# A change to a kernel

A Trainium2 kernel in raw Bass. Each change is traced through the code before it is run; then its result is given, and at the end why.

## The inputs

From the reference program:

~~~python
kernel_name = 'mk_adj_ffn_d1_adj_r2_904bc1'
~~~

The reference program's inputs, by name, type and shape:

~~~text
x: float32 [128, 128, 128]
adj: bool [128, 128, 128]
L0_gnn_W: float32 [128, 128]
L0_gnn_att_src: float32 [1, 4, 1, 32]
L0_gnn_att_dst: float32 [1, 4, 1, 32]
L0_ffn_ln1_w: float32 [128]
L0_ffn_ln2_w: float32 [128]
L0_ffn_wq: float32 [128, 128]
L0_ffn_wk: float32 [64, 128]
L0_ffn_wv: float32 [64, 128]
L0_ffn_wo: float32 [128, 128]
L0_ffn_router_w: float32 [8, 128]
L0_ffn_w1: float32 [8, 341, 128]
L0_ffn_w2: float32 [8, 128, 341]
L0_ffn_w3: float32 [8, 341, 128]
~~~

## The kernel

This version passes the check below. Parts that the changes do not touch are left out, as marked.

~~~python
from contextlib import ExitStack
import numpy as np
import concourse.bass as bass
from concourse import mybir
from concourse.alu_op_type import AluOpType as ALU
F32 = mybir.dt.float32
BF16 = mybir.dt.bfloat16
U8 = mybir.dt.uint8
U32 = mybir.dt.uint32
I32 = mybir.dt.int32
ACT = mybir.ActivationFunctionType
AX = mybir.AxisListType
B, L, C = 128, 128, 128
NH, HD = 4, 32
NE, HID = 8, 341
GB = 4
NG = B // GB
GW, HW = HD + 2, HD + 1
SKEW = HD - 1
HC = [(0, 128), (128, 128), (256, HID - 256)]
ROW = C + 2
REGION = B + 1
NT = 2 * B + NE
TOK = B * L
BIG = float(2.0 ** 100)
RING = 8
EPS_LN, EPS_RMS, EPS_TOP = 1e-5, 1e-6, 1e-9
ROUTE = 28
ORDER = """T.yT G.xn G.h A.hN G.p1.0 T.wo A.q T.ms A.k A.kr A.v A.kk G.o1.0 T.f A.s2.0 G.p1.1 T.lg A.o2.0
G.v1.0 G.o1.1 G.p1.2 G.v1.1 A.s2.1 T.rank A.v2.0 G.o1.2 G.p1.3 A.o2.1 G.v1.2 A.s2.2 G.o1.3
A.v2.1 A.o2.2 A.s2.3 G.v1.3 N.nx A.v2.2 M.na A.o2.3 T.sc A.v2.3""".split()
def tables():
# ... lines 33 to 37 left out
    cos, sin = np.tile(cos, (NH, 1)), np.tile(sin, (NH, 1))
# ... lines 39 to 46 left out
    small[:, 3 * NE + 1:] = p[:, None] + first.reshape(1, -1) - GB * L
    return {"rope": rope.reshape(128, 4 * L), "ident": np.eye(128, dtype=np.float32),
            "causal": np.where(np.tril(np.ones((L, L), bool)), 0.0, -BIG).astype(np.float32),
            "before": (p[:, None] < p[None]).astype(np.float32), "small": small,
            "tileno": np.arange(NT, dtype=np.float32)[None]}
def gnn_moe_block(nc, x, adj, W, WT, att_src, att_dst, ln1, ln2, wq, wqr, wk, wkr, wv, wo, router,
                  w1, w3, w2, rope_h, ident_h, causal_h, before_h, small_h, tileno_h, out):
    ctx = ExitStack()
    with ctx:
        def sb(name, shape, dt=F32):
            return ctx.enter_context(nc.sbuf_tensor(name, shape, dt))
        def sem(name):
            return ctx.enter_context(nc.semaphore(name))
        def two(name, shape, dt=F32):
            return [sb(f"{name}{i}", shape, dt) for i in range(2)]
        def dram(name, shape):
            return nc.dram_tensor(name, shape, F32, kind="Internal").ap()
        routed = dram("routed", [(NE * REGION + NE) * L, ROW])
        parts = dram("parts", [2 * TOK + 2 * NE * L, C])
        base_d = dram("base_d", [TOK, C])
        ident = sb("ident", [128, 128])
        identb = sb("identb", [128, 128], BF16)
        tmp_f = sb("tmp_f", [128, 2, 128])
        causal = sb("causal", [128, 128], BF16)
        before = sb("before", [128, 128], BF16)
        onesb = sb("onesb", [128, 128], BF16)
        rope = sb("rope", [128, 4, L])
        small = sb("small", [128, 3 * NE + 1 + 2 * GB])
        expno, region0, partno = small[:, 0:NE], small[:, NE:2 * NE], small[:, 2 * NE:2 * NE + 1]
        tileno = sb("tileno", [1, NT])
        ln1c = sb("ln1c", [C, 1])
        ln2c = sb("ln2c", [C, 1])
        half = sb("half", [128, 2, GB])
        w_oc = sb("w_oc", [C, C])
        att = sb("att", [C, 2 * NH])
        wh = sb("wh", [C, NH, HD + 1])
        wd = sb("wd", [C, NH, L])
        projw = sb("projw", [C, 4, C])
        wv_s = sb("wv_s", [C, C])
        wo_s = sb("wo_s", [C, C])
        rout = sb("rout", [C, 128])
        w1_s = sb("w1_s", [C, NE, HID])
        w3_s = sb("w3_s", [C, NE, HID])
        w2_s = sb("w2_s", [128, NE, 3, C])
        xs = two("xs", [L, GB, C])
        adj8 = two("adj8", [L, GB, L], U8)
        mask = sb("mask", [L, GB, L], BF16)
        st_g, mv_g = sb("st_g", [L, GB, 6]), sb("mv_g", [L, GB, 2])
        ve_g, rstd = sb("ve_g", [L, GB]), sb("rstd", [L, GB])
        xn, xnT = sb("xn", [L, GB, C]), sb("xnT", [C, GB, L])
        hE = sb("hE", [L, GB, NH * GW + 1])
        tb, ub = sb("tb", [L, NH, L]), two("ub", [L, NH, L])
        nm1 = sb("nm1", [L, GB, NH])
        p1, pT1 = two("p1", [L, NH, L]), two("pT1", [L, NH, L])
        ri1, og = sb("ri1", [L, GB, NH]), sb("og", [L, GB, C])
        x1 = two("x1", [L, GB, C])
        st_a, mv_a = sb("st_a", [L, GB, 6]), sb("mv_a", [L, GB, 2])
        va, rr = sb("va", [L, 2, GB]), sb("rr", [L, 2, GB])
        z, hN, hT = two("z", [L, GB, C]), sb("hN", [L, GB, C]), sb("hT", [C, GB, L])
        qa, qb, qT = sb("qa", [C, GB, L]), sb("qb", [C, GB, L]), sb("qT", [C, GB, L])
        ka, kb, kk = sb("ka", [C, GB, L]), sb("kb", [C, GB, L]), sb("kk", [C, GB, L])
        kbd = sb("kbd", [C, GB, NH, L])
        vE = sb("vE", [L, GB, NH * HW + 2])
        nm2 = sb("nm2", [L, GB, NH])
        p2, pT2 = two("p2", [L, NH, L]), two("pT2", [L, NH, L])
        ri2, y = sb("ri2", [L, GB, NH]), two("y", [L, GB, C])
        yT, x2, sq = sb("yT", [C, GB, L]), sb("x2", [L, GB, C]), sb("sq", [L, GB, C])
        ms, ve_t, r3 = sb("ms", [L, GB]), sb("ve_t", [L, GB]), sb("r3", [L, GB])
        fx = [two(f"fx{k}", [L, GB, ROW]) for k in range(2)]
        fT, bs = sb("fT", [C, GB, L]), two("bs", [L, GB, C])
        lg, mx8, ix8 = sb("lg", [L, GB, NE]), sb("mx8", [L, GB, 8]), sb("ix8", [L, GB, 8], U32)
        ixf, d8, e8 = sb("ixf", [L, 2, GB]), sb("d8", [L, GB, 8]), sb("e8", [L, GB, 8])
        se, s12, den, rden = sb("se", [L, GB]), sb("s12", [L, GB]), sb("den", [L, GB]), sb("rden", [L, GB])
        oh, ohb = sb("oh", [L, 2, GB, NE]), sb("ohb", [L, GB, NE], BF16)
        pos, mp = sb("pos", [L, GB, NE]), sb("mp", [L, 2, GB, NE])
        runc = two("runc", [128, NE])
        dcur = two("dcur", [L, 2 * GB])
        slotf = sb("slotf", [L, 2 * GB])
        slot = two("slot", [L, 2 * GB], I32)
        padx = sb("padx", [L, 2 * NE, ROW])
        cnt, cnti, nti = sb("cnt", [128, NE]), sb("cnti", [128, NE], I32), sb("nti", [128, NE], I32)
        ntf, jump, cum = sb("ntf", [128, NE]), sb("jump", [128, NE]), sb("cum", [128, NE])
        padi = sb("padi", [128, NE], I32)
        ex, tr, ty = two("ex", [1, NT]), two("tr", [1, NT]), sb("ty", [1, NT])
        exi, tri = sb("exi", [1, NT], I32), sb("tri", [1, NT], I32)
        xt = [sb(f"xt{i}", [128, ROW]) for i in range(RING)]
        ys = [sb(f"ys{i}", [128, C]) for i in range(RING)]
        xT, sg, hu, hsT = two("xT", [C, 128]), two("sg", [128, HID]), two("hu", [128, HID]), two("hsT", [128, 3, 128])
        c_in = [[x1[i], z[i], y[i]] for i in range(2)]
        c_s, c_o = [xs[0], xs[1]], [bs[0], bs[1]]
        bank = [ctx.enter_context(nc.psum_tensor(f"bank{i}", [128, 512], F32)) for i in range(8)]
        g0, g1, g2, g3, a0, a1, a3, t2 = bank
        gp = [g0, g1]
        h1_p, h3_p, x_p, hs_p, y_p = [g0, g1], [g2, g3], a0, a1, [a3, t2]
        names = """ld_c ld_w prep0 prep prep_ps half_ ready wscale xl0 xl1 al0 al1
        mask st_g mv_g ve_g rstd xn xnT_ps xnT hp_ps hE P_ps t u m1 e1 pT1_ps pT1 pv1 ri1 og x1
        st_a mv_a va norm_a z hN hT_ps hT proj qa qb qT ka kb kk kd kp vE s_ps m2 e2
        pT2_ps pT2 pv2 ri2 y yT_ps yT wo_ps x2 sq ve_t r3 fx fx1 fT_ps fT lg_ps route e8 onehot
        rank_ps base bst0 bst1 sc0 sc1 padst padsc table
        tab xtr xT h1 h3 htr sg hu hsT yp ys
        ci0 ci1 csum cnt_ cout ost0 ost1 turn_dve turn_pool""".split()
        names += [f"{n}{r}" for n in ("xq", "zs") for r in range(RING)]
        S = {n: sem("s_" + n) for n in names}
        block = ctx.enter_context(nc.Block())
        def heads(ps, at, n):
            a = ps[:, 0:1]
            return bass.AP(a.tensor, a.offset + at, [a.ap[0], [128 + SKEW, NH], [1, n]])
        def late(v, k):
            return not isinstance(v, int) or v >= k
        def phase1(eng, steps):
            def body(g, p, on):
                shifted = {"M": steps(g + 1, 1 - p), "B": steps(g - 1, 1 - p)}
                now = steps(g, p)
                for step in ORDER:
                    stage, name, *j = step.split(".")
                    parts = shifted.get(stage, now)
                    if {"M": "G", "B": "T"}.get(stage, stage) in on and name in parts:
                        parts[name](*map(int, j))
            parts = steps(-1, 1)
            for name in ("nx",):
                if name in parts:
                    parts[name]()
            body(0, 0, "NG")
            body(1, 1, "NGA")
            body(2, 0, "NGAT")
            body(3, 1, "NGAT")
            with eng.Fori(2, NG // 2 - 1) as i:
# ... lines 174 to 179 left out
        NCONST = 17 + 2 * NH
        @block.sync
        def _(sp):
            loads = [(ident[:], ident_h), (tmp_f[:, 0, :], causal_h), (tmp_f[:, 1, :], before_h),
                     (small[:], small_h), (tileno[:], tileno_h), (rope[:].rearrange("p a b -> p (a b)"), rope_h),
                     (ln1c[:], ln1.rearrange("(c a) -> c a", a=1)), (ln2c[:], ln2.rearrange("(c a) -> c a", a=1)),
# ... lines 186 to 211 left out
                def f():
                    t = g - 2
                    sp.wait_ge(S["base"], t + 1)
                    sp.dma_start(base_d[bass.ds(t * GB * L, GB * L), :].rearrange("(b l) c -> l b c", l=L),
                                 bs[p][:]).then_inc(S[f"bst{p}"], 16)
# ... lines 217 to 224 left out
            def load_tile(k, r):
                tile = sp.value_load(tri[0:1, bass.ds(k + r, 1)], min_val=0, max_val=NE * REGION + NE - 1)
                if late(k, RING):
                    sp.wait_ge(S[f"zs{r}"], 16 // RING * k)
                sp.dma_start(xt[r][:], by_tile[bass.ds(tile, 1)].rearrange("a p c -> p (a c)")).then_inc(S[f"xq{r}"], 16)
# ... lines 230 to 240 left out
            def load_parts(g, p):
                if late(g, 2):
                    sp.wait_ge(S["cout"], g - 1)
                for d, s in zip(c_in[p], srcs):
                    sp.dma_start(d[:], s[:, bass.ds(g * GB, GB), :]).then_inc(S[f"ci{p}"], 16)
# ... lines 246 to 251 left out
        def _(pool):
# ... lines 253 to 258 left out
            pool.iota(padx[:, :, C].bitcast(I32), pattern=[[L, 2 * NE]], base=2 * TOK,
                      channel_multiplier=1).then_inc(S["ready"], 1)
            pool.memset(vE[:], 1.0).then_inc(S["ready"], 1)
            pool.memset(kbd[:], 0.0).then_inc(S["ready"], 1)
            pool.wait_ge(S["half_"], 1)
            pool.wait_ge(S["ready"], 4)
            def steps(g, p):
                a, t = g - 1, g - 2
                def nx():
                    n, q = g + 1, 1 - p
                    pool.wait_ge(S[f"al{q}"], (n - q) * 8 + 16)
                    if late(n, 1):
                        pool.wait_ge(S["P_ps"], 4 * n)
                    pool.sem_inc(S["turn_pool"], 1)
                    pool.tensor_scalar(mask[:], adj8[q][:], BIG, -BIG, ALU.mult, ALU.add).then_inc(S["mask"], 1)
                    if late(n, 1):
                        pool.wait_ge(S["xn"], 4 * n)
                    pool.wait_ge(S["ve_g"], n + 1)
                    pool.tensor_tensor(rstd[:], ve_g[:], half[:, 0, :], ALU.pow).then_inc(S["rstd"], 1)
                def na():
                    pool.wait_ge(S["va"], a + 1)
                    if late(a, 1):
                        pool.wait_ge(S["hN"], 4 * a)
                    pool.tensor_tensor(rr[:], va[:], half[:], ALU.pow).then_inc(S["norm_a"], 1)
                def ms_():
                    if late(t, 1):
                        pool.wait_ge(S["fx"], 4 * t)
                        pool.wait_ge(S["fx1"], t)
                    pool.wait_ge(S["ve_t"], t + 1)
                    pool.tensor_tensor(r3[:], ve_t[:], half[:, 0, :], ALU.pow).then_inc(S["r3"], 1)
                    if late(t, 2):
                        pool.wait_ge(S[f"bst{p}"], 8 * (t - p))
                    pool.wait_ge(S["x2"], t + 1)
                    pool.tensor_tensor(bs[p][:], x1[p][:], x2[:], ALU.add).then_inc(S["base"], 1)
                def v1(j):
                    pool.wait_ge(S["og"], 4 * g + j + 1)
                    if j == 0 and late(g, 2):
                        pool.wait_ge(S["hN"], 4 * (g - 1))
                        pool.wait_ge(S["base"], g - 1)
                    pool.tensor_tensor(x1[p][:, j, :], xs[p][:, j, :], og[:, j, :], ALU.add).then_inc(S["x1"], 1)
                def sc():
                    pool.wait_ge(S["route"], ROUTE * t + ROUTE)
                    pool.wait_ge(S["fx1"], t + 1)
                    pool.sem_inc(S["turn_pool"], 1)
                    for k in range(2):
                        for j in range(GB):
                            i = k * GB + j
                            pool.indirect_dma_start(routed, bass.IndirectOffsetOnAxis(slot[p][:, i:i + 1], 0),
                                                    fx[k][p][:, j, :], None).then_inc(S[f"sc{p}"], 16)
# ... lines 308 to 321 left out
        def _(act):
            def steps(g, p):
                a, t = g - 1, g - 2
                def yT_():
                    act.wait_ge(S["yT_ps"], t + 1)
                    if late(t, 1):
                        act.wait_ge(S["wo_ps"], t)
                    act.activation(yT[:].rearrange("c b l -> c (b l)"), t2[:], ACT.Copy).then_inc(S["yT"], 1)
                def xn_():
                    act.wait_ge(S["xnT_ps"], g + 1)
                    if late(g, 1):
                        act.wait_ge(S["P_ps"], 4 * g)
                    act.activation(xnT[:].rearrange("c b l -> c (b l)"), g3[:], ACT.Copy).then_inc(S["xnT"], 1)
                def hN_():
                    act.wait_ge(S["hT_ps"], a + 1)
                    if late(a, 1):
                        act.wait_ge(S["proj"], 5 * a)
                    act.activation(hT[:].rearrange("c b l -> c (b l)"), a3[:], ACT.Copy).then_inc(S["hT"], 1)
                def h():
                    act.wait_ge(S["hp_ps"], g + 1)
                    if late(g, 1):
                        act.wait_ge(S["pv1"], 4 * g)
                        act.wait_ge(S["t"], 4 * g)
                    for i in range(2):
                        act.activation(hE[:, 2 * i:2 * i + 2, 0:NH * GW].rearrange("p b (h w) -> p b h w", w=GW)[:, :, :, 0:HD + 1],
                                       gp[i][:, 0:2 * NH * (HD + 1)].rearrange("p (b h w) -> p b h w", b=2, h=NH),
                                       ACT.Copy).then_inc(S["hE"], 1)
                def v():
                    act.wait_ge(S["proj"], 5 * a + 5)
                    if late(a, 1):
                        act.wait_ge(S["pv2"], 4 * a)
                    act.activation(vE[:, :, 0:NH * HW].rearrange("p b (h w) -> p b h w", w=HW)[:, :, :, 0:HD],
                                   a1[:].rearrange("p (b h w) -> p b h w", b=GB, h=NH), ACT.Copy).then_inc(S["vE"], 1)
                def kk_():
                    act.wait_ge(S["kk"], a + 1)
                    if late(a, 1):
                        act.wait_ge(S["s_ps"], 4 * a)
                    for h in (2, 3):
                        o = slice(h * HD, (h + 1) * HD)
                        act.activation(kbd[o, :, h, :], kk[o, :, :], ACT.Copy).then_inc(S["kp"], 1)
                def wo_():
                    act.wait_ge(S["x2"], t + 1)
                    if late(t, 1):
                        act.wait_ge(S["ve_t"], t)
                        act.wait_ge(S["sq"], t)
                    for j in range(GB):
                        last = act.activation(sq[:, j, :], x2[:, j, :], ACT.Square, accum_out=ms[:, j:j + 1])
                    last.then_inc(S["sq"], 1)
                def f_():
                    act.wait_ge(S["fT_ps"], t + 1)
                    if late(t, 1):
                        act.wait_ge(S["lg_ps"], t)
                    act.activation(fT[:].rearrange("c b l -> c (b l)"), t2[:], ACT.Copy).then_inc(S["fT"], 1)
                    if late(t, 2):
                        act.wait_ge(S[f"sc{p}"], 64 * (t - p))
                    for j in range(GB):
                        last = act.activation(fx[1][p][:, j, 0:C], x2[:, j, :], ACT.Copy, scale=r3[:, j:j + 1])
                    last.then_inc(S["fx1"], 1)
                def lg_():
                    act.wait_ge(S["route"], ROUTE * t + 10)
                    act.activation(e8[:], d8[:], ACT.Exp).then_inc(S["e8"], 1)
                def exp1(j):
                    act.wait_ge(S["m1"], 4 * g + j + 1)
                    if late(g, 1) or j >= 2:
                        act.wait_ge(S["pT1_ps"], 4 * g + j - 1)
                    for h in range(NH):
                        last = act.activation(p1[j % 2][:, h, :], ub[j % 2][:, h, :], ACT.Exp, bias=nm1[:, j, h:h + 1])
                    last.then_inc(S["e1"], 1)
                def exp2(j):
                    act.wait_ge(S["m2"], 4 * a + j + 1)
                    if late(a, 1) or j >= 2:
                        act.wait_ge(S["pT2_ps"], 4 * a + j - 1)
                    for h in range(NH):
                        last = act.activation(p2[j % 2][:, h, :], a0[:, h * L:(h + 1) * L], ACT.Exp, bias=nm2[:, j, h:h + 1])
                    last.then_inc(S["e2"], 1)
                def out1(j):
                    act.wait_ge(S["pT1_ps"], 4 * g + j + 1)
                    if late(g, 1) or j >= 2:
                        act.wait_ge(S["pv1"], 4 * g + j - 1)
                    act.activation(pT1[j % 2][:].rearrange("c b l -> c (b l)"), g2[:], ACT.Copy).then_inc(S["pT1"], 1)
                def out2(j):
                    act.wait_ge(S["pT2_ps"], 4 * a + j + 1)
                    if late(a, 1) or j >= 2:
                        act.wait_ge(S["pv2"], 4 * a + j - 1)
                    act.activation(pT2[j % 2][:].rearrange("c b l -> c (b l)"), a1[:], ACT.Copy).then_inc(S["pT2"], 1)
                def rank():
                    if isinstance(g, int) and g == 2:
                        act.wait_ge(S["ld_w"], 16 * 5)
                        act.activation(w1_s[:], w1_s[:], ACT.Copy, scale=ln2c[:]).then_inc(S["wscale"], 1)
                        act.activation(w3_s[:], w3_s[:], ACT.Copy, scale=ln2c[:]).then_inc(S["wscale"], 1)
                return {"yT": yT_, "xn": xn_, "hN": hN_, "h": h, "v": v, "kk": kk_, "wo": wo_, "f": f_, "lg": lg_, "rank": rank,
                        "p1": exp1, "s2": exp2, "o1": out1, "o2": out2}
            act.wait_ge(S["ready"], 4)
            act.wait_ge(S["prep"], 1)
            phase1(act, steps)
            def gate(k, q):
                act.wait_ge(S["h1"], k + 1)
                if late(k, 2):
                    act.wait_ge(S["hu"], k - 1)
                act.activation(sg[q][:], h1_p[q][:, 0:HID], ACT.Silu).then_inc(S["sg"], 1)
            def out_h(k, q):
                act.wait_ge(S["htr"], k + 1)
                if late(k, 2):
                    act.wait_ge(S["yp"], k - 1)
                act.activation(hsT[q][:, 0:2, :].rearrange("p a b -> p (a b)"), hs_p[:, 0:256], ACT.Copy)
                act.activation(hsT[q][0:HC[2][1], 2, :], hs_p[0:HC[2][1], 256:384], ACT.Copy).then_inc(S["hsT"], 1)
            gate(0, 0)
            gate(1, 1)
            out_h(0, 0)
            with act.Fori(1, NT // 2) as i:
                k = i * 2
                for q in range(2):
                    gate(k + q, q)
                    out_h(k + q - 1, 1 - q)
            out_h(NT - 1, 1)
            with act.Fori(0, NG // 2) as i:
                g = i * 2
                for p in range(2):
                    act.wait_ge(S["cout"], g + p + 1)
                    act.dma_start(out[bass.ds((g + p) * GB, GB)].rearrange("b l c -> l b c"), c_o[p][:]).then_inc(S[f"ost{p}"], 16)
# ... lines 442 to 444 left out
        def _(dve):
            dve.wait_ge(S["ld_c"], 16 * NCONST)
            dve.wait_ge(S["prep0"], 2)
            dve.memset(onesb[:], 1.0)
            dve.tensor_copy(identb[:], ident[:])
            dve.tensor_copy(causal[:], tmp_f[:, 0, :])
            dve.tensor_copy(before[:], tmp_f[:, 1, :])
            dve.tensor_copy(runc[1][:], region0)
# ... lines 453 to 456 left out
            dve.wait_ge(S["prep_ps"], 1)
            dve.tensor_copy(wh[:, :, HD], a0[:, 0:NH])
            dve.tensor_copy(wd[:], a0[:, NH:2 * NH].unsqueeze(2).broadcast_to([C, NH, L])).then_inc(S["prep"], 1)
            dve.wait_ge(S["prep"], 1)
            dve.wait_ge(S["ready"], 4)
            def steps(g, p):
                a, t, pa = g - 1, g - 2, 1 - p
                n_route = [0]
                def link(ins, last=True):
                    n_route[0] += 1
                    ins.then_inc(S["route"], 1)
                    if last:
                        dve.wait_ge(S["route"], ROUTE * t + n_route[0])
# ... lines 470 to 498 left out
                def xn_():
                    dve.wait_ge(S["rstd"], g + 1)
                    if late(g, 1):
                        dve.wait_ge(S["xnT_ps"], g)
                    for j in range(GB):
                        dve.tensor_scalar(xn[:, j, :], xs[p][:, j, :], mv_g[:, j, 0:1], rstd[:, j:j + 1],
                                          ALU.subtract, ALU.mult).then_inc(S["xn"], 1)
                def hN_():
                    dve.wait_ge(S["norm_a"], a + 1)
                    if late(a, 1):
                        dve.wait_ge(S["hT_ps"], a)
                    if late(a, 2):
                        dve.wait_ge(S["x2"], a - 1)
                    for j in range(GB):
                        dve.tensor_scalar(hN[:, j, :], x1[pa][:, j, :], mv_a[:, j, 0:1], rr[:, 1, j:j + 1],
                                          ALU.subtract, ALU.mult)
                        dve.tensor_scalar(z[pa][:, j, :], x1[pa][:, j, :], mv_a[:, j, 0:1], rr[:, 0, j:j + 1],
                                          ALU.subtract, ALU.mult).then_inc(S["hN"], 1)
                def wo_():
                    dve.wait_ge(S["wo_ps"], t + 1)
                    if late(t, 1):
                        dve.wait_ge(S["base"], t)
                        dve.wait_ge(S["fx1"], t)
                    dve.tensor_tensor(x2[:].rearrange("p b c -> p (b c)"), t2[:],
                                      z[p][:].rearrange("p b c -> p (b c)"), ALU.add).then_inc(S["x2"], 1)
                def ms_():
                    dve.wait_ge(S["sq"], t + 1)
                    if late(t, 1):
                        dve.wait_ge(S["r3"], t)
                    dve.tensor_scalar(ve_t[:], ms[:], 1.0 / C, EPS_RMS, ALU.mult, ALU.add).then_inc(S["ve_t"], 1)
                def f_():
                    dve.wait_ge(S["r3"], t + 1)
                    if late(t, 2):
                        dve.wait_ge(S[f"sc{p}"], 64 * (t - p))
                    for j in range(GB):
                        dve.tensor_scalar(fx[0][p][:, j, 0:C], x2[:, j, :], r3[:, j:j + 1], None,
                                          ALU.mult).then_inc(S["fx"], 1)
                def turn(dst, src, i, n):
                    dve.wait_ge(S["proj"], 5 * a + n)
                    return dve.tensor_tensor(dst[:], src[:].rearrange("c (b l) -> c b l", b=GB),
                                             rope[:, i, :].unsqueeze(1).broadcast_to([C, GB, L]), ALU.mult)
                def q_():
                    if late(a, 1):
                        dve.wait_ge(S["s_ps"], 4 * a)
                        dve.wait_ge(S["kp"], 2 * a)
                        dve.wait_ge(S["kd"], 2 * a)
                    turn(qa, a0, 0, 1).then_inc(S["qa"], 1)
                    turn(qb, a1, 1, 2).then_inc(S["qb"], 1)
                    dve.wait_ge(S["qa"], a + 1)
                    dve.wait_ge(S["qb"], a + 1)
                    dve.tensor_tensor(qT[:], qa[:], qb[:], ALU.add).then_inc(S["qT"], 1)
                def k_():
                    turn(ka, a3, 2, 3).then_inc(S["ka"], 1)
                def kr_():
                    turn(kb, a0, 3, 4).then_inc(S["kb"], 1)
                def kk_():
                    dve.wait_ge(S["ka"], a + 1)
                    dve.wait_ge(S["kb"], a + 1)
                    dve.tensor_tensor(kk[:], ka[:], kb[:], ALU.add).then_inc(S["kk"], 1)
                    dve.wait_ge(S["kk"], a + 1)
                    for h in (0, 1):
                        o = slice(h * HD, (h + 1) * HD)
                        dve.tensor_copy(kbd[o, :, h, :], kk[o, :, :]).then_inc(S["kd"], 1)
                def scores1(j):
                    dve.wait_ge(S["P_ps"], 4 * g + j + 1)
                    dve.wait_ge(S["hE"], 2 * g + 2)
                    if late(g, 1) or j:
                        dve.wait_ge(S["u"], 4 * g + j)
                    dve.tensor_tensor(tb[:], gp[j % 2][:].rearrange("p (h l) -> p h l", h=NH),
                                      hE[:, j, 0:NH * GW].rearrange("p (h w) -> p h w", w=GW)[:, :, HD:HD + 1].broadcast_to([L, NH, L]),
                                      ALU.add).then_inc(S["t"], 1)
                    dve.wait_ge(S["t"], 4 * g + j + 1)
                    if late(g, 1) or j >= 2:
                        dve.wait_ge(S["e1"], 4 * g + j - 1)
                    u = ub[j % 2]
                    dve.scalar_tensor_tensor(out=u[:].rearrange("p h l -> p (h l)"), in0=tb[:].rearrange("p h l -> p (h l)"), scalar=0.2,
                                             in1=tb[:].rearrange("p h l -> p (h l)"), op0=ALU.mult, op1=ALU.max).then_inc(S["u"], 1)
                    dve.wait_ge(S["u"], 4 * g + j + 1)
                    if late(g, 1) and j == 0:
                        dve.wait_ge(S["e1"], 4 * g)
                    dve.tensor_reduce(nm1[:, j, :], u[:], AX.X, ALU.max, negate=True).then_inc(S["m1"], 1)
                def max2(j):
                    dve.wait_ge(S["s_ps"], 4 * a + j + 1)
                    if late(a, 1) and j == 0:
                        dve.wait_ge(S["e2"], 4 * a)
                    dve.tensor_reduce(nm2[:, j, :], a0[:].rearrange("p (h l) -> p h l", h=NH), AX.X, ALU.max,
                                      negate=True).then_inc(S["m2"], 1)
                def mix(j, ps, pv, ri, s_ri, dst, s_dst, one, n):
                    dve.wait_ge(S[pv], 4 * n + j + 1)
                    dve.reciprocal(ri[:, j, :], heads(ps, one, 1).rearrange("p h a -> p (h a)")).then_inc(S[s_ri], 1)
                    dve.wait_ge(S[s_ri], 4 * n + j + 1)
                    dve.tensor_tensor(dst[:, j, :].rearrange("p (h d) -> p h d", h=NH), heads(ps, 0, HD),
                                      ri[:, j, :].unsqueeze(2).broadcast_to([L, NH, HD]), ALU.mult).then_inc(S[s_dst], 1)
                def mix1(j):
                    if late(g, 1) and j == 0:
                        dve.wait_ge(S["x1"], 4 * g)
                    mix(j, g3, "pv1", ri1, "ri1", og, "og", GW - 1, g)
                def mix2(j):
                    if late(a, 2) and j == 0:
                        dve.wait_ge(S["yT_ps"], a - 1)
                    mix(j, a3, "pv2", ri2, "ri2", y[pa], "y", HD, a)
                def route1():
                    dve.wait_ge(S["lg_ps"], t + 1)
                    link(dve.tensor_copy(lg[:], t2[:].rearrange("p (b n) -> p b n", b=GB)[:, :, 0:NE]))
                    dve.sem_inc(S["turn_dve"], 1)
                    for j in range(GB):
                        link(dve.max(mx8[:, j, :], lg[:, j, :]), j == GB - 1)
                    dve.sem_inc(S["turn_dve"], 1)
                    for j in range(GB):
                        link(dve.max_index(ix8[:, j, :], mx8[:, j, :], lg[:, j, :]), j == GB - 1)
                    if late(t, 1):
                        dve.wait_ge(S["e8"], t)
                    link(dve.tensor_tensor(d8[:], mx8[:], mx8[:, :, 0:1].broadcast_to([L, GB, 8]), ALU.subtract), False)
                    link(dve.tensor_copy(ixf[:].rearrange("p k b -> p b k"), ix8[:, :, 0:2]))
                    n8 = 2 * GB
                    link(dve.tensor_tensor(oh[:].rearrange("p k b e -> p (k b) e"), expno.unsqueeze(1).broadcast_to([L, n8, NE]),
                                           ixf[:].rearrange("p k b -> p (k b)").unsqueeze(2).broadcast_to([L, n8, NE]), ALU.is_equal))
                    if late(t, 1):
                        dve.wait_ge(S["rank_ps"], t)
                    link(dve.tensor_tensor(ohb[:], oh[:, 0], oh[:, 1], ALU.add), False)
                    dve.wait_ge(S["e8"], t + 1)
                    link(dve.tensor_reduce(se[:], e8[:], AX.X, ALU.add), False)
                    link(dve.tensor_tensor(s12[:], e8[:, :, 0], e8[:, :, 1], ALU.add))
                    link(dve.scalar_tensor_tensor(out=den[:], in0=se[:], scalar=EPS_TOP, in1=s12[:], op0=ALU.mult, op1=ALU.add))
# ... lines 623 to 628 left out
                def route2():
                    dve.wait_ge(S["rank_ps"], t + 1)
                    link(dve.tensor_tensor(pos[:], t2[:, 0:GB * NE].rearrange("p (b e) -> p b e", e=NE),
                                           runc[1 - p][:].unsqueeze(1).broadcast_to([L, GB, NE]), ALU.add), False)
                    link(dve.tensor_tensor(runc[p][:], t2[:, GB * NE:(GB + 1) * NE], runc[1 - p][:], ALU.add))
                    for k in range(2):
                        link(dve.tensor_tensor(mp[:, k], oh[:, k], pos[:], ALU.mult), k == 1)
                    link(dve.tensor_reduce(slotf[:], mp[:].rearrange("p k b e -> p (k b) e"), AX.X, ALU.add))
                    link(dve.tensor_copy(slot[p][:], slotf[:]))
                return {"nx": nx, "na": na, "xn": xn_, "hN": hN_, "wo": wo_, "ms": ms_, "f": f_, "q": q_, "k": k_, "kr": kr_, "kk": kk_, "lg": route1,
                        "rank": route2, "p1": scores1, "s2": max2, "v1": mix1, "v2": mix2}
            phase1(dve, steps)
            steps = [0]
            def link(ins):
                steps[0] += 1
                ins.then_inc(S["csum"], 1)
                dve.wait_ge(S["csum"], steps[0])
# ... lines 646 to 667 left out
            def out_x(k, q):
                dve.wait_ge(S["xtr"], k + 1)
                if late(k, 2):
                    dve.wait_ge(S["h3"], k - 1)
                dve.tensor_copy(xT[q][:], x_p[:, 0:128]).then_inc(S["xT"], 1)
            def gated(k, q):
                dve.wait_ge(S["h3"], k + 1)
                dve.wait_ge(S["sg"], k + 1)
                if late(k, 2):
                    dve.wait_ge(S["htr"], k - 1)
                dve.tensor_tensor(hu[q][:], h3_p[q][:, 0:HID], sg[q][:], ALU.mult).then_inc(S["hu"], 1)
            def weigh(k, r):
                dve.wait_ge(S["yp"], k + 1)
                if late(k, RING):
                    dve.wait_ge(S[f"zs{r}"], 16 // RING * (k - r))
                dve.tensor_scalar(ys[r][:], y_p[r % 2][:, 0:C], xt[r][:, C + 1:C + 2], None, ALU.mult).then_inc(S["ys"], 1)
            def step(k, r, late2=True, last=False):
                if not last:
                    out_x(k + 1, (r + 1) % 2)
                gated(k, r % 2)
                if late2:
                    weigh(k - 2, (r - 2) % RING)
# ... lines 690 to 699 left out
            def total(g, p):
                dve.wait_ge(S[f"ci{p}"], 24 * (g - p) + 48)
                b_, y0, y1 = c_in[p]
                if late(g, 2):
                    dve.wait_ge(S[f"ost{p}"], 8 * (g - p))
                dve.tensor_tensor(c_s[p][:], y0[:], y1[:], ALU.add).then_inc(S["cnt_"], 1)
                dve.wait_ge(S["cnt_"], g + 1)
                dve.tensor_tensor(c_o[p][:], c_s[p][:], b_[:], ALU.add).then_inc(S["cout"], 1)
# ... lines 708 to 713 left out
        def _(pe):
            pe.wait_ge(S["ld_c"], 16 * NCONST)
            pe.matmul(a0[:, 0:2 * NH], w_oc[:], att[:], start=True, stop=True).then_inc(S["prep_ps"], 1)
            pe.wait_ge(S["prep"], 1)
            pe.wait_ge(S["ready"], 4)
            def flip(ps, src, n=GB):
                for j in range(n):
                    last = pe.transpose(ps[:, j * 128:(j + 1) * 128], src[:, j, 0:128], ident[:])
                return last
            def steps(g, p):
                a, t, pa = g - 1, g - 2, 1 - p
                def yT_():
                    pe.wait_ge(S["y"], 4 * t + 4)
                    if late(t, 1):
                        pe.wait_ge(S["route"], ROUTE * t)
                    flip(t2, y[p]).then_inc(S["yT_ps"], 1)
                def xn_():
                    pe.wait_ge(S["xn"], 4 * g + 4)
                    if late(g, 1):
                        pe.wait_ge(S["og"], 4 * g)
                    flip(g3, xn).then_inc(S["xnT_ps"], 1)
                def hN_():
                    pe.wait_ge(S["hN"], 4 * a + 4)
                    if late(a, 1):
                        pe.wait_ge(S["y"], 4 * a)
                    flip(a3, hN).then_inc(S["hT_ps"], 1)
                def wo_():
                    pe.wait_ge(S["yT"], t + 1)
                    for j in range(GB):
                        last = pe.matmul(t2[:, j * C:(j + 1) * C], yT[:, j, :], wo_s[:], start=True, stop=True)
                    last.then_inc(S["wo_ps"], 1)
                def h_():
                    pe.wait_ge(S["xnT"], g + 1)
                    if late(g, 1):
                        pe.wait_ge(S["t"], 4 * g)
                    w = NH * (HD + 1)
                    for j in range(GB):
                        last = pe.matmul(gp[j // 2][:, (j % 2) * w:(j % 2 + 1) * w], xnT[:, j, :],
                                         wh[:].rearrange("c h w -> c (h w)"), start=True, stop=True)
                    last.then_inc(S["hp_ps"], 1)
                hTf = hT[:].rearrange("c b l -> c (b l)")
                def q_():
                    pe.wait_ge(S["hT"], a + 1)
                    if late(a, 1):
                        pe.wait_ge(S["e2"], 4 * a)
                        pe.wait_ge(S["pT2"], 4 * a)
                    pe.matmul(a0[:], projw[:, 0, :], hTf, start=True, stop=True).then_inc(S["proj"], 1)
                    pe.matmul(a1[:], projw[:, 1, :], hTf, start=True, stop=True).then_inc(S["proj"], 1)
                def k_():
                    pe.matmul(a3[:], projw[:, 2, :], hTf, start=True, stop=True).then_inc(S["proj"], 1)
                def kr_():
                    pe.wait_ge(S["qa"], a + 1)
                    pe.matmul(a0[:], projw[:, 3, :], hTf, start=True, stop=True).then_inc(S["proj"], 1)
                def v_():
                    pe.wait_ge(S["qb"], a + 1)
                    for j in range(GB):
                        last = pe.matmul(a1[:, j * C:(j + 1) * C], hT[:, j, :], wv_s[:], start=True, stop=True)
                    last.then_inc(S["proj"], 1)
                def term1(j):
                    pe.wait_ge(S["mask"], g + 1)
                    if j < 2:
                        pe.wait_ge(S["hE"], 2 * g + 2)
                    else:
                        pe.wait_ge(S["t"], 4 * g + j - 1)
                    ps = gp[j % 2]
                    pe.matmul(ps[:].rearrange("p (h l) -> p h l", h=NH), identb[:],
                              mask[:, j, :].unsqueeze(1).broadcast_to([L, NH, L]), start=True, stop=False)
                    for h in range(NH):
                        last = pe.matmul(ps[:, h * L:(h + 1) * L], wd[:, h, :], xnT[:, j, :], start=False, stop=h == NH - 1)
                    last.then_inc(S["P_ps"], 1)
                def score2(j):
                    if j == 0:
                        pe.wait_ge(S["qT"], a + 1)
                        pe.wait_ge(S["kd"], 2 * a + 2)
                        pe.wait_ge(S["kp"], 2 * a + 2)
                    else:
                        pe.wait_ge(S["e2"], 4 * a + j)
                    pe.matmul(a0[:].rearrange("p (h l) -> p h l", h=NH), identb[:],
                              causal[:].unsqueeze(1).broadcast_to([L, NH, L]), start=True, stop=False)
                    pe.matmul(a0[:], qT[:, j, :], kbd[:, j].rearrange("c h l -> c (h l)"), start=False, stop=True).then_inc(S["s_ps"], 1)
                def probs1(j):
                    pe.wait_ge(S["e1"], 4 * g + j + 1)
                    if late(g, 1) or j:
                        pe.wait_ge(S["pT1"], 4 * g + j)
                    flip(g2, p1[j % 2]).then_inc(S["pT1_ps"], 1)
                def probs2(j):
                    pe.wait_ge(S["e2"], 4 * a + j + 1)
                    if j:
                        pe.wait_ge(S["pT2"], 4 * a + j)
                    else:
                        pe.wait_ge(S["vE"], a + 1)
                    flip(a1, p2[j % 2]).then_inc(S["pT2_ps"], 1)
                def values1(j):
                    pe.wait_ge(S["pT1"], 4 * g + j + 1)
                    if j:
                        pe.wait_ge(S["og"], 4 * g + j)
                    for h in range(NH):
                        o = h * (GW - SKEW)
                        last = pe.matmul(g3[:, h * 128:(h + 1) * 128], pT1[j % 2][:, h, :], hE[:, j, o:o + 128], start=True, stop=True)
                    last.then_inc(S["pv1"], 1)
                def values2(j):
                    pe.wait_ge(S["pT2"], 4 * a + j + 1)
                    if j:
                        pe.wait_ge(S["y"], 4 * a + j)
                    else:
                        pe.wait_ge(S["ka"], a + 1)
                    for h in range(NH):
                        o = h * (HW - SKEW)
                        last = pe.matmul(a3[:, h * 128:(h + 1) * 128], pT2[j % 2][:, h, :], vE[:, j, o:o + 128], start=True, stop=True)
                    last.then_inc(S["pv2"], 1)
                def f_():
                    pe.wait_ge(S["fx"], 4 * t + 4)
                    flip(t2, fx[0][p]).then_inc(S["fT_ps"], 1)
                def lg_():
                    pe.wait_ge(S["fT"], t + 1)
                    for j in range(GB):
                        last = pe.matmul(t2[:, j * 128:(j + 1) * 128], fT[:, j, :], rout[:], start=True, stop=True)
                    last.then_inc(S["lg_ps"], 1)
                def rank():
                    pe.wait_ge(S["route"], ROUTE * t + 13)
                    for j in range(GB + 1):
                        o = t2[:, j * NE:(j + 1) * NE]
                        if j < GB:
                            last = pe.matmul(o, before[:], ohb[:, j, :], start=True, stop=j == 0)
                        for i in range(j):
                            last = pe.matmul(o, onesb[:], ohb[:, i, :], start=j == GB and i == 0, stop=i == j - 1)
                    last.then_inc(S["rank_ps"], 1)
                return {"yT": yT_, "xn": xn_, "hN": hN_, "wo": wo_, "h": h_, "q": q_, "k": k_, "kr": kr_, "v": v_, "f": f_, "lg": lg_,
                        "rank": rank, "p1": term1, "s2": score2, "o1": probs1, "o2": probs2, "v1": values1, "v2": values2}
            phase1(pe, steps)
            pe.wait_ge(S["wscale"], 2)
            pe.wait_ge(S["table"], 1)
            def turn_x(k, r):
                pe.wait_ge(S[f"xq{r}"], 16 // RING * (k - r) + 16)
                if late(k, 1):
                    pe.wait_ge(S["xT"], k)
                pe.transpose(x_p[:, 0:128], xt[r][:, 0:C], ident[:]).then_inc(S["xtr"], 1)
            def up(w, ps, k, q, e, s, used):
                if late(k, 2):
                    pe.wait_ge(S[used], k - 1)
                pe.matmul(ps[q][:, 0:HID], xT[q][:], w[:, bass.ds(e, 1), :].rearrange("c a n -> c (a n)"),
                          start=True, stop=True).then_inc(S[s], 1)
            def turn_h(k, q):
                pe.wait_ge(S["hu"], k + 1)
                if late(k, 1):
                    pe.wait_ge(S["hsT"], k)
                for c, (o, n) in enumerate(HC):
                    last = pe.transpose(hs_p[0:n, c * 128:(c + 1) * 128], hu[q][:, o:o + n], ident[:])
                last.then_inc(S["htr"], 1)
            def down(k, q, e):
                pe.wait_ge(S["hsT"], k + 1)
                if late(k, 2):
                    pe.wait_ge(S["ys"], k - 1)
                for c, (o, n) in enumerate(HC):
                    last = pe.matmul(y_p[q][:, 0:C], hsT[q][0:n, c, :], w2_s[0:n, bass.ds(e, 1), c, :].rearrange("p a c -> p (a c)"),
                                     start=c == 0, stop=c == 2)
                last.then_inc(S["yp"], 1)
            def expert(k):
                return pe.value_load(exi[0:1, bass.ds(k, 1)], min_val=0, max_val=NE - 1)
            def ring(k, first=False, last=False):
                e = {n: expert(k + n) for n in ((0,) if first else (-2, -1, 0))}
                for r in range(RING):
                    q = r % 2
# ... lines 877 to 888 left out
            turn_x(0, 0)
            ring(0, first=True)
            with pe.Fori(1, NT // RING - 1) as i:
                ring(i * RING)
            e = ring(NT - RING, last=True)
            turn_h(NT - 1, 1)
            down(NT - 2, 0, e[RING - 2])
            down(NT - 1, 1, e[RING - 1])
def kernel(**inputs):
# ... lines 898 to 904 left out
    def turned(w):
        return np.concatenate([w[:, HD // 2:], w[:, :HD // 2]], 1)
    def cols(w):
        return w.reshape(C, C).T
    arrays = {
# ... lines 910 to 913 left out
        "w1": a["ffn_w1"].transpose(2, 0, 1), "w3": a["ffn_w3"].transpose(2, 0, 1), "w2": a["ffn_w2"].transpose(0, 2, 1),
        "rope_h": tb["rope"], "ident_h": tb["ident"], "causal_h": tb["causal"], "before_h": tb["before"],
        "small_h": tb["small"], "tileno_h": tb["tileno"],
    }
    arrays = {"in_" + k: np.ascontiguousarray(v) for k, v in arrays.items()}
    nc = bacc.Bacc("TRN2", target_bir_lowering=False, num_devices=1)
    args = [nc.dram_tensor(k, v.shape, mybir.dt.from_np(v.dtype), kind="ExternalInput").ap() for k, v in arrays.items()]
    out = nc.dram_tensor("out_0", (B, L, C), F32, kind="ExternalOutput").ap()
# ... lines 922 to 925 left out
~~~

## The check

Each version is built for the chip and then run in the instruction-level simulator with its race detector on. The run must end, and the outputs must be finite and agree with the reference within bounds. A version can fail by a data race, a semaphore race, a deadlock, NaN or inf, wrong values, a read of memory that it has not written, or a refusal by the build. The simulator fills memory that was never written with NaN and refuses most reads of bytes that still belong to an earlier tile. The race detector takes semaphore waits and drains, with what follows from them, as order. Queue order serves between TensorE's matmuls and transposes, except in the row-tile case below; on another engine it does not order a compute instruction's write after an earlier compute instruction's read, whatever the distance. It also counts as data races, when nothing orders them, two engines on one PSUM bank and 32-partition quadrant, reads included; two matmuls from different row tiles of one tiling mode into one bank and quadrant; and two Pool instructions in which different Q7 cores both read or both write the same 16 partitions, the cores being counted from each operand's start partition. A wait on an engine's compute instruction covers its earlier compute instructions. Most reads of SBUF or PSUM bytes last written under another tensor's name are refused, padding included.

## Change 1, to the kernel above

~~~diff
--- before.py
+++ after.py
@@ -105,7 +105,7 @@
         z, hN, hT = two("z", [L, GB, C]), sb("hN", [L, GB, C]), sb("hT", [C, GB, L])
         qa, qb, qT = sb("qa", [C, GB, L]), sb("qb", [C, GB, L]), sb("qT", [C, GB, L])
         ka, kb, kk = sb("ka", [C, GB, L]), sb("kb", [C, GB, L]), sb("kk", [C, GB, L])
-        kbd = sb("kbd", [C, GB, NH, L])
+        kbd = sb("kbd", [C, GB, 2, L])
         vE = sb("vE", [L, GB, NH * HW + 2])
         nm2 = sb("nm2", [L, GB, NH])
         p2, pT2 = two("p2", [L, NH, L]), two("pT2", [L, NH, L])
@@ -134,8 +134,12 @@
         xT, sg, hu, hsT = two("xT", [C, 128]), two("sg", [128, HID]), two("hu", [128, HID]), two("hsT", [128, 3, 128])
         c_in = [[x1[i], z[i], y[i]] for i in range(2)]
         c_s, c_o = [xs[0], xs[1]], [bs[0], bs[1]]
-        bank = [ctx.enter_context(nc.psum_tensor(f"bank{i}", [128, 512], F32)) for i in range(8)]
-        g0, g1, g2, g3, a0, a1, a3, t2 = bank
+        bank = [ctx.enter_context(nc.psum_tensor(f"bank{i}", [128, 512], F32)) for i in range(6)]
+        g0, g1, g2, g3, a3, t2 = bank
+        a01 = ctx.enter_context(nc.psum_tensor("a01", [128, 2, 512], F32))
+        a0, a1 = a01[:, 0, :], a01[:, 1, :]
+        s2_p = a01[:, :, 0:2 * L].rearrange("p r (h l) -> p r h l", h=2)
+        pT2_p = a01[:, :, 2 * L:4 * L].rearrange("p r (h l) -> p r h l", h=2)
         gp = [g0, g1]
         h1_p, h3_p, x_p, hs_p, y_p = [g0, g1], [g2, g3], a0, a1, [a3, t2]
         names = """ld_c ld_w prep0 prep prep_ps half_ ready wscale xl0 xl1 al0 al1
@@ -358,7 +362,7 @@
                         act.wait_ge(S["s_ps"], 4 * a)
                     for h in (2, 3):
                         o = slice(h * HD, (h + 1) * HD)
-                        act.activation(kbd[o, :, h, :], kk[o, :, :], ACT.Copy).then_inc(S["kp"], 1)
+                        act.activation(kbd[o, :, h % 2, :], kk[o, :, :], ACT.Copy).then_inc(S["kp"], 1)
                 def wo_():
                     act.wait_ge(S["x2"], t + 1)
                     if late(t, 1):
@@ -392,7 +396,7 @@
                     if late(a, 1) or j >= 2:
                         act.wait_ge(S["pT2_ps"], 4 * a + j - 1)
                     for h in range(NH):
-                        last = act.activation(p2[j % 2][:, h, :], a0[:, h * L:(h + 1) * L], ACT.Exp, bias=nm2[:, j, h:h + 1])
+                        last = act.activation(p2[j % 2][:, h, :], s2_p[:, h // 2, h % 2, :], ACT.Exp, bias=nm2[:, j, h:h + 1])
                     last.then_inc(S["e2"], 1)
                 def out1(j):
                     act.wait_ge(S["pT1_ps"], 4 * g + j + 1)
@@ -403,7 +407,8 @@
                     act.wait_ge(S["pT2_ps"], 4 * a + j + 1)
                     if late(a, 1) or j >= 2:
                         act.wait_ge(S["pv2"], 4 * a + j - 1)
-                    act.activation(pT2[j % 2][:].rearrange("c b l -> c (b l)"), a1[:], ACT.Copy).then_inc(S["pT2"], 1)
+                    act.activation(pT2[j % 2][:].rearrange("c (r h) l -> c r (h l)", r=2), a01[:, :, 2 * L:4 * L],
+                                   ACT.Copy).then_inc(S["pT2"], 1)
                 def rank():
                     if isinstance(g, int) and g == 2:
                         act.wait_ge(S["ld_w"], 16 * 5)
@@ -558,7 +563,7 @@
                     dve.wait_ge(S["kk"], a + 1)
                     for h in (0, 1):
                         o = slice(h * HD, (h + 1) * HD)
-                        dve.tensor_copy(kbd[o, :, h, :], kk[o, :, :]).then_inc(S["kd"], 1)
+                        dve.tensor_copy(kbd[o, :, h % 2, :], kk[o, :, :]).then_inc(S["kd"], 1)
                 def scores1(j):
                     dve.wait_ge(S["P_ps"], 4 * g + j + 1)
                     dve.wait_ge(S["hE"], 2 * g + 2)
@@ -581,7 +586,7 @@
                     dve.wait_ge(S["s_ps"], 4 * a + j + 1)
                     if late(a, 1) and j == 0:
                         dve.wait_ge(S["e2"], 4 * a)
-                    dve.tensor_reduce(nm2[:, j, :], a0[:].rearrange("p (h l) -> p h l", h=NH), AX.X, ALU.max,
+                    dve.tensor_reduce(nm2[:, j, :].rearrange("p (r h) -> p r h", r=2), s2_p, AX.X, ALU.max,
                                       negate=True).then_inc(S["m2"], 1)
                 def mix(j, ps, pv, ri, s_ri, dst, s_dst, one, n):
                     dve.wait_ge(S[pv], 4 * n + j + 1)
@@ -786,11 +791,16 @@
                         pe.wait_ge(S["qT"], a + 1)
                         pe.wait_ge(S["kd"], 2 * a + 2)
                         pe.wait_ge(S["kp"], 2 * a + 2)
+                        pe.wait_ge(S["vE"], a + 1)
                     else:
                         pe.wait_ge(S["e2"], 4 * a + j)
-                    pe.matmul(a0[:].rearrange("p (h l) -> p h l", h=NH), identb[:],
-                              causal[:].unsqueeze(1).broadcast_to([L, NH, L]), start=True, stop=False)
-                    pe.matmul(a0[:], qT[:, j, :], kbd[:, j].rearrange("c h l -> c (h l)"), start=False, stop=True).then_inc(S["s_ps"], 1)
+                    for r in range(2):
+                        pe.matmul(s2_p[:, r], identb[:], causal[:].unsqueeze(1).broadcast_to([L, 2, L]), start=True, stop=False)
+                    for r in range(2):
+                        o = slice(r * 64, (r + 1) * 64)
+                        last = pe.matmul(a01[:, r, 0:2 * L], qT[o, j, :], kbd[o, j].rearrange("c h l -> c (h l)"),
+                                         start=False, stop=True)
+                    last.then_inc(S["s_ps"], 1)
                 def probs1(j):
                     pe.wait_ge(S["e1"], 4 * g + j + 1)
                     if late(g, 1) or j:
@@ -800,9 +810,9 @@
                     pe.wait_ge(S["e2"], 4 * a + j + 1)
                     if j:
                         pe.wait_ge(S["pT2"], 4 * a + j)
-                    else:
-                        pe.wait_ge(S["vE"], a + 1)
-                    flip(a1, p2[j % 2]).then_inc(S["pT2_ps"], 1)
+                    for h in range(NH):
+                        last = pe.transpose(pT2_p[:, h // 2, h % 2, :], p2[j % 2][:, h, :], ident[:])
+                    last.then_inc(S["pT2_ps"], 1)
                 def values1(j):
                     pe.wait_ge(S["pT1"], 4 * g + j + 1)
                     if j:
~~~

### Trace

1. The hunks in order.
- `kbd` becomes `[C, GB, 2, L]` instead of `[C, GB, NH, L]`.
- `a0` and `a1` become the halves of one PSUM tensor `a01 [128, 2, 512]`. `s2_p` is columns 0:256 of both banks, `pT2_p` columns 256:512 of both.
- ACT `kk_` writes `kbd[o, :, h % 2, :]` for h = 2, 3.
- ACT `exp2` reads `s2_p[:, h // 2, h % 2, :]`.
- ACT `out2` reads `a01[:, :, 256:512]`, so both banks.
- DVE `kk_` writes slots `h % 2` for h = 0, 1.
- DVE `max2` reduces `s2_p`.
- PE `score2` gains `wait_ge(S["vE"], a + 1)` at j = 0, two causal matmuls, then two K=64 matmuls.
- PE `probs2` loses the `vE` wait and transposes into both banks.

2. Shapes and space. `kbd` shrinks. PSUM holds 6 tensors of 2 KiB plus one of 4 KiB, which is 16 KiB, all 8 banks. Each matmul output (256 columns of fp32) stays in one bank. `a0` and `a1` are now access patterns; `a0[:, 0:2 * NH]`, `hs_p[0:n, ...]` and `a1[:]` still slice them properly. `heads` is called only with `g3` and `a3`, which remain tensors. The `max2` input is [p, 2, 2, 128] with steps 512, 128, 1, and its output is [p, 2, 2]. The `out2` output is [p, 2, 256] against an input of [p, 2, 256]. These agree.

3. Do the K=64 products give the same scores? Head 0 fills rows 0:32 slot 0, head 1 rows 32:64 slot 1, head 2 rows 64:96 slot 0, head 3 rows 96:128 slot 1. The memset of `kbd[:]` to 0.0 fills the rest. For r = 0, `qT[0:64]` against `kbd[0:64, j]` gives heads 0 and 1 side by side; for r = 1 it gives heads 2 and 3. The values are right.

4. Do the accumulation bits survive? The causal matmul for r has `start=True` and clears the bits of bank r only, then sets columns 0:256. The second loop adds with `start=False`. No other start falls in those banks between the two. The transposes clear bits in the same banks later, when the score group is closed. Clearing leaves data in place, so `pT2_p` data is not damaged either. The Trainium skill's PSUM page says the clear touches bits over the whole bank, not data.

5. Do the two row tiles meet in one bank? The r = 0 product starts at row 0 and writes bank 0 of `a01`; the r = 1 product starts at row 64 and writes bank 1. All other printed matmuls use the full array (85 rows at the smallest). There is no meeting of row tiles here.

6. Start of a group, `score2(0)`. `a1` was last read by ACT `v`, covered by the added `S["vE"] >= a + 1`. `a0` was last read by DVE `kr`; `kd >= 2a + 2` follows `kb`. ACT `v` needs `proj >= 5a + 5`, which PE `v_` issues before s2.0, so the moved wait makes no cycle. The previous `out2(3)` is covered by `S["pT2"] >= 4 * a` in `q_`. The start is ordered.

7. Can the transposes of `probs2(j)` meet a reader of the scores? They wait for `e2 >= 4a + j + 1`. `exp2(j)` itself waited for `m2 >= 4a + j + 1`, so both score readers are done. For j > 0, `pT2 >= 4a + j` covers the earlier `out2`. This side is ordered.

8. Can `score2(j)` meet `out2(j-1)`? Earlier, scores lived in `a0` and pT2 in `a1`, so no wait was needed. Now both use both banks. For j > 0, `score2` waits only for `e2 >= 4a + j`, which is `exp2(j-1)`. ACT issues `out2(j-1)` after `exp2(j-1)`, so that value does not cover it. Order must come from other waits in the PE stream.

9. Case j = 1 with G on. ORDER has `A.o2.0 G.v1.0 G.o1.1 G.p1.2 G.v1.1 A.s2.1`. On PE, `values1(1)` waits for `pT1 >= 4g + 2`, which `out1(1)` raises. On ACT `o2.0` precedes `o1.1`, and a wait on an engine's compute instruction covers its earlier compute instructions. So `out2(0)` is done before `score2(1)`. This case is ordered, through a G step.

10. Case j = 2. ORDER has `G.o1.2 G.p1.3 A.o2.1 G.v1.2 A.s2.2`.
- PE after `o2.1`: `values1(2)` waits for `pT1 >= 4g + 3` and `og >= 4g + 2`, then `score2(2)` waits for `e2 >= 4a + 2`.
- ACT: `out1(2)` (raises pT1 to 4g + 3), `exp1(3)`, then `out2(1)`. The pT1 increment comes before `out2(1)` and does not cover it.
- `og` reaches 4g + 2 in DVE `mix1(1)`, which waits for `pv1`, raised by PE before `o2.1`; no link to `out2(1)`.
- `e2 = 4a + 2` comes from `exp2(1)`, already required by `probs2(1)`.
- `A.v2.0`, issued earlier on PE, waits only for `pT2 >= 4a + 1`; `A.v2.1` with `pT2 >= 4a + 2` comes after `s2.2`.
Nothing orders `out2(1)` against `score2(2)`.

11. With numbers, `body(1, 1, "NGA")` gives g = 1, a = 0. PE transposes for j = 1 and raises `pT2_ps` to 2; ACT then reads columns 256:512 of both banks. PE goes on through four `values1` matmuls, waiting for pT1 >= 7 (from `out1(2)`) and og >= 6, then starts the causal matmul into columns 0:256 of the same banks with `e2 >= 2` already met. The bytes differ, but the bank and all four quadrants are the same, and reads count. This trip is in printed code.

12. Remaining places. For j = 3, ORDER has `G.o1.3 A.v2.1 A.o2.2 A.s2.3`: PE issues `score2(3)` directly after the transposes of `o2.2`, with only `e2 >= 4a + 3`, already met. `out2(2)` is just becoming ready, so the overlap is immediate and again unordered. The closing lines of `phase1` are left out; they are not needed for this finding.

13. Weighing. Layout, values, bits, row tiles and the start of a group hold. In the bodies where G runs, the missing link is between `out2(j-1)` on ACT and `score2(j)` on PE for j = 2 and 3, present from the first body with A. No wait is circular and finite values are kept, so the forecast is a PSUM bank conflict between ACT's read of `a01` and PE's write, reported as a data race.

Verdict before the run: it fails with a data race (chance of passing: 4 in 100).

### Result

The version failed with a data race.

~~~text
PsumBankConflict: PSUM bank conflict (core 0): Activation READ(a01) and the earlier PE WRITE(a01) both use PSUM bank 6, partitions 0-31, and nothing orders them: the earlier instruction is PE instruction #146 and engine Activation is only synchronized with PE instructions through #141.
Prior Instruction I-4744 :  PE Matmult wait:S[s_e2]>=2 out=[dt.float32@a01_set:[[1024, 128], [1, 256]]] in=[dt.bfloat16@causal_set:[[128, 128], [0, 2], [1, 128]], dt.bfloat16@identb_set:[[128, 128], [1, 128]]] start_tensor_calc=True stop_tensor_calc=False tile_size=(128, 128) tile_position=(0, 0) 
Current Instruction I-1216 : ACT Activation wait:S[s_pT2_ps]>=2 out=[dt.float32@pT21_set:[[512, 128], [1, 512]]] in=[dt.float32@a01_set+256:[[1024, 128], [512, 2], [1, 256]], 0, 1, 0] func=ActivationFunctionType.Copy  update:S[s_pT2]++1
~~~

## Trying a fix

Step 10 found it. The message's PE Matmult with `s_e2>=2` is the r = 0 causal matmul of `score2(2)` at a = 0; its Activation with `s_pT2_ps>=2` is `out2(1)`. They meet in bank 6, and `score2` lacks a wait on `pT2` for j > 0.

~~~diff
--- before.py
+++ after.py
@@ -795,4 +795,5 @@
                     else:
                         pe.wait_ge(S["e2"], 4 * a + j)
+                        pe.wait_ge(S["pT2"], 4 * a + j)
                     for r in range(2):
                         pe.matmul(s2_p[:, r], identb[:], causal[:].unsqueeze(1).broadcast_to([L, 2, L]), start=True, stop=False)
~~~

`pT2 >= 4 * a + j` puts `out2(j - 1)` before every write of `score2(j)`, and through `s_ps` before the reads of `max2(j)`. The new risk is a cycle, but `o2.(j-1)` precedes `s2.j` in `ORDER`, and `out2(2)` needs only `pv2` from `v2.0`, already issued. At j = 0, `q_` holds the previous group. What remains is a fault in the K=64 matmuls that the early stop hid, which looks unlikely. Chance of passing: 91 in 100.

The patched version passed the check.

The run confirms that `pT2 >= 4 * a + j` before `score2(j)` closes the conflict, and that no cycle or second fault showed; the patched version was not run on a chip. It cures the fault and gives up the overlap of `score2(j)`, and of what follows it on PE, with `out2(j - 1)`. The forecast's "`out2(2)` needs only `pv2`" is false: it also waits for `pT2_ps >= 4 * a + 3`, raised by `probs2(2)`, issued before `score2(3)`.

## Why change 1 failed

The deciding rule is in the Trainium skill's PSUM page: engines are kept apart by bank and 32-partition quadrant, not by address, and a read counts. Before the change, separate banks for scores and pT2 protected these lines. By that page, overlapping accesses raise `PSUM_COLLISION` and a colliding reader mostly gets wrong data, so a chip is exposed too wherever the two overlap in time.

The trace in hindsight. Steps 8, 10 and 11 decided it and hold on the missing order. Step 10 has one false detail: `A.v2.0` "waits only for `pT2 >= 4a + 1`"; at j = 0 it also waits for `ka >= a + 1`, which gives no order with `out2(1)`. Step 12's j = 3 pair is the same fault, not run apart, and the patched version's one line covers it. At j = 1 that line repeats, where G runs, the order that step 9 found. The pass supports, within the simulator and only together, the K=64 split and `kbd` layout of steps 3 to 5.

To carry over. When two PSUM operands that had a bank each are repacked as column halves of the same banks, check each access of one half against every access of the other by a different engine, by bank and quadrant, reads included; here it was a read against the next TensorE write. A wait on an instruction that the reader's engine issues before the read does not cover the read.
